# Prefetching the gather indices on the Vector engine, and a reordered first block with a shared per-tile routine on the Tensor and Scalar engines

A Trainium2 kernel in raw Bass, reviewed for correctness before it was run.

## The reference

~~~python
import numpy as np
import jax
import jax.numpy as jnp
def _softmax(x, axis=-1):
    return jax.nn.softmax(x, axis=axis)
def _gelu(x):
    return jax.nn.gelu(x, approximate=True)
def _silu(x):
    return jax.nn.silu(x)
def _sigmoid(x):
    return jax.nn.sigmoid(x)
def _layernorm(x, axis=-1, eps=1e-05):
    m = jnp.mean(x, axis=axis, keepdims=True)
    v = jnp.var(x, axis=axis, keepdims=True)
    return (x - m) / jnp.sqrt(v + eps)
def _scatter_add(tgt, idx, src, axis=0):
    return tgt.at[idx].add(src)
def _segment_sum(src, seg, n):
    return jax.ops.segment_sum(src, seg, n)
kernel_name = 'mk_dlrm_tower_d1_rec_r8_bd5c98'
def setup_inputs(seed: int=0):
    np.random.seed(seed)
    _w = jnp.asarray
    def _rec_inputs():
        import jax
        import jax.numpy as jnp
        _tk = jax.random.key(seed)
        dense_ctx = jax.random.normal(jax.random.fold_in(_tk, 190), (2048, 16), jnp.float32)
        ids = jnp.stack([jax.random.randint(jax.random.fold_in(_tk, 200 + f), (2048,), 0, v, jnp.int32) for f, v in enumerate([125000, 1250, 125000, 12500, 1250, 125000, 12500, 12500, 12500, 1000, 12500, 1250, 1000, 12500, 1250, 125000, 1000, 1000, 1250, 1250, 125000, 1250, 1250, 1000, 125000, 1250])], axis=1)
        tbl_0 = 0.05 * jax.random.normal(jax.random.fold_in(_tk, 500 + 0), (125000, 32), jnp.float32)
        tbl_1 = 0.05 * jax.random.normal(jax.random.fold_in(_tk, 500 + 1), (1250, 32), jnp.float32)
        tbl_2 = 0.05 * jax.random.normal(jax.random.fold_in(_tk, 500 + 2), (125000, 32), jnp.float32)
        tbl_3 = 0.05 * jax.random.normal(jax.random.fold_in(_tk, 500 + 3), (12500, 32), jnp.float32)
        tbl_4 = 0.05 * jax.random.normal(jax.random.fold_in(_tk, 500 + 4), (1250, 32), jnp.float32)
        tbl_5 = 0.05 * jax.random.normal(jax.random.fold_in(_tk, 500 + 5), (125000, 32), jnp.float32)
        tbl_6 = 0.05 * jax.random.normal(jax.random.fold_in(_tk, 500 + 6), (12500, 32), jnp.float32)
        tbl_7 = 0.05 * jax.random.normal(jax.random.fold_in(_tk, 500 + 7), (12500, 32), jnp.float32)
        tbl_8 = 0.05 * jax.random.normal(jax.random.fold_in(_tk, 500 + 8), (12500, 32), jnp.float32)
        tbl_9 = 0.05 * jax.random.normal(jax.random.fold_in(_tk, 500 + 9), (1000, 32), jnp.float32)
        tbl_10 = 0.05 * jax.random.normal(jax.random.fold_in(_tk, 500 + 10), (12500, 32), jnp.float32)
        tbl_11 = 0.05 * jax.random.normal(jax.random.fold_in(_tk, 500 + 11), (1250, 32), jnp.float32)
        tbl_12 = 0.05 * jax.random.normal(jax.random.fold_in(_tk, 500 + 12), (1000, 32), jnp.float32)
        tbl_13 = 0.05 * jax.random.normal(jax.random.fold_in(_tk, 500 + 13), (12500, 32), jnp.float32)
        tbl_14 = 0.05 * jax.random.normal(jax.random.fold_in(_tk, 500 + 14), (1250, 32), jnp.float32)
        tbl_15 = 0.05 * jax.random.normal(jax.random.fold_in(_tk, 500 + 15), (125000, 32), jnp.float32)
        tbl_16 = 0.05 * jax.random.normal(jax.random.fold_in(_tk, 500 + 16), (1000, 32), jnp.float32)
        tbl_17 = 0.05 * jax.random.normal(jax.random.fold_in(_tk, 500 + 17), (1000, 32), jnp.float32)
        tbl_18 = 0.05 * jax.random.normal(jax.random.fold_in(_tk, 500 + 18), (1250, 32), jnp.float32)
        tbl_19 = 0.05 * jax.random.normal(jax.random.fold_in(_tk, 500 + 19), (1250, 32), jnp.float32)
        tbl_20 = 0.05 * jax.random.normal(jax.random.fold_in(_tk, 500 + 20), (125000, 32), jnp.float32)
        tbl_21 = 0.05 * jax.random.normal(jax.random.fold_in(_tk, 500 + 21), (1250, 32), jnp.float32)
        tbl_22 = 0.05 * jax.random.normal(jax.random.fold_in(_tk, 500 + 22), (1250, 32), jnp.float32)
        tbl_23 = 0.05 * jax.random.normal(jax.random.fold_in(_tk, 500 + 23), (1000, 32), jnp.float32)
        tbl_24 = 0.05 * jax.random.normal(jax.random.fold_in(_tk, 500 + 24), (125000, 32), jnp.float32)
        tbl_25 = 0.05 * jax.random.normal(jax.random.fold_in(_tk, 500 + 25), (1250, 32), jnp.float32)
        _rk = jax.random.fold_in(_tk, 7)
        W_top1 = 0.0606339 * jax.random.normal(jax.random.fold_in(_tk, 801), (272, 512), jnp.float32)
        W_top2 = 0.0441942 * jax.random.normal(jax.random.fold_in(_tk, 802), (512, 256), jnp.float32)
        W_top3 = 0.0625 * jax.random.normal(jax.random.fold_in(_tk, 803), (256, 1), jnp.float32)
        b_top1 = jnp.zeros((512,), jnp.float32)
        b_top2 = jnp.zeros((256,), jnp.float32)
        return (dense_ctx, ids, tbl_0, tbl_1, tbl_2, tbl_3, tbl_4, tbl_5, tbl_6, tbl_7, tbl_8, tbl_9, tbl_10, tbl_11, tbl_12, tbl_13, tbl_14, tbl_15, tbl_16, tbl_17, tbl_18, tbl_19, tbl_20, tbl_21, tbl_22, tbl_23, tbl_24, tbl_25, W_top1, b_top1, W_top2, b_top2, W_top3)
    dense_ctx, ids, tbl_0, tbl_1, tbl_2, tbl_3, tbl_4, tbl_5, tbl_6, tbl_7, tbl_8, tbl_9, tbl_10, tbl_11, tbl_12, tbl_13, tbl_14, tbl_15, tbl_16, tbl_17, tbl_18, tbl_19, tbl_20, tbl_21, tbl_22, tbl_23, tbl_24, tbl_25, W_top1, b_top1, W_top2, b_top2, W_top3 = _rec_inputs()
    def _L0_rec_setup():
        import jax, jax.numpy as jnp
        import numpy as np
        M_FIELDS = 26
        H1 = 128
        H2 = 128
        BATCH = 256
        EMB_K = 32
        def _cin_layer(x_prev, x0, W, b):
            return jnp.einsum('bik,bjk,hij->bhk', x_prev, x0, W) + b[None, :, None]
        key = jax.random.key(seed)
        k0, k1, k2, k3, k4 = jax.random.split(key, 5)
        inputs = jax.random.normal(k0, (BATCH, M_FIELDS, EMB_K), dtype=jnp.float32)
        W1 = jax.random.normal(k1, (H1, M_FIELDS, M_FIELDS), dtype=jnp.float32) * 0.05
        b1 = jax.random.normal(k2, (H1,), dtype=jnp.float32) * 0.05
        W2 = jax.random.normal(k3, (H2, H1, M_FIELDS), dtype=jnp.float32) * 0.05
        b2 = jax.random.normal(k4, (H2,), dtype=jnp.float32) * 0.05
        return {'inputs': inputs, 'W1': W1, 'b1': b1, 'W2': W2, 'b2': b2}
    _L0_rec_all = _L0_rec_setup()
    _L0_rec_in = {k: v for k, v in _L0_rec_all.items() if k in ('W1', 'b1', 'W2', 'b2')}
    del _L0_rec_all
    return {'dense_ctx': dense_ctx, 'ids': ids, 'tbl_0': tbl_0, 'tbl_1': tbl_1, 'tbl_2': tbl_2, 'tbl_3': tbl_3, 'tbl_4': tbl_4, 'tbl_5': tbl_5, 'tbl_6': tbl_6, 'tbl_7': tbl_7, 'tbl_8': tbl_8, 'tbl_9': tbl_9, 'tbl_10': tbl_10, 'tbl_11': tbl_11, 'tbl_12': tbl_12, 'tbl_13': tbl_13, 'tbl_14': tbl_14, 'tbl_15': tbl_15, 'tbl_16': tbl_16, 'tbl_17': tbl_17, 'tbl_18': tbl_18, 'tbl_19': tbl_19, 'tbl_20': tbl_20, 'tbl_21': tbl_21, 'tbl_22': tbl_22, 'tbl_23': tbl_23, 'tbl_24': tbl_24, 'tbl_25': tbl_25, 'W_top1': W_top1, 'b_top1': b_top1, 'W_top2': W_top2, 'b_top2': b_top2, 'W_top3': W_top3, 'L0_rec_W1': _L0_rec_in['W1'], 'L0_rec_b1': _L0_rec_in['b1'], 'L0_rec_W2': _L0_rec_in['W2'], 'L0_rec_b2': _L0_rec_in['b2']}
def reference(dense_ctx, ids, tbl_0, tbl_1, tbl_2, tbl_3, tbl_4, tbl_5, tbl_6, tbl_7, tbl_8, tbl_9, tbl_10, tbl_11, tbl_12, tbl_13, tbl_14, tbl_15, tbl_16, tbl_17, tbl_18, tbl_19, tbl_20, tbl_21, tbl_22, tbl_23, tbl_24, tbl_25, W_top1, b_top1, W_top2, b_top2, W_top3, L0_rec_W1, L0_rec_b1, L0_rec_W2, L0_rec_b2):
    import jax
    import jax.numpy as jnp
    def _L0_rec_ref(inputs, W1, b1, W2, b2):
        import jax, jax.numpy as jnp
        import numpy as np
        M_FIELDS = 26
        H1 = 128
        H2 = 128
        BATCH = 256
        EMB_K = 32
        def _cin_layer(x_prev, x0, W, b):
            return jnp.einsum('bik,bjk,hij->bhk', x_prev, x0, W) + b[None, :, None]
        x1 = _cin_layer(inputs, inputs, W1, b1)
        x2 = _cin_layer(x1, inputs, W2, b2)
        res = jnp.concatenate([x1, x2], axis=1)
        return jnp.sum(res, axis=-1)
    e = jnp.stack([tbl_0[ids[:, 0]], tbl_1[ids[:, 1]], tbl_2[ids[:, 2]], tbl_3[ids[:, 3]], tbl_4[ids[:, 4]], tbl_5[ids[:, 5]], tbl_6[ids[:, 6]], tbl_7[ids[:, 7]], tbl_8[ids[:, 8]], tbl_9[ids[:, 9]], tbl_10[ids[:, 10]], tbl_11[ids[:, 11]], tbl_12[ids[:, 12]], tbl_13[ids[:, 13]], tbl_14[ids[:, 14]], tbl_15[ids[:, 15]], tbl_16[ids[:, 16]], tbl_17[ids[:, 17]], tbl_18[ids[:, 18]], tbl_19[ids[:, 19]], tbl_20[ids[:, 20]], tbl_21[ids[:, 21]], tbl_22[ids[:, 22]], tbl_23[ids[:, 23]], tbl_24[ids[:, 24]], tbl_25[ids[:, 25]]], axis=1)
    z = _L0_rec_ref(e, L0_rec_W1, L0_rec_b1, L0_rec_W2, L0_rec_b2)
    z = z.reshape(z.shape[0], -1)
    h = jnp.concatenate([z, dense_ctx], axis=1)
    h = jnp.maximum(h @ W_top1 + b_top1, 0.0)
    h = jnp.maximum(h @ W_top2 + b_top2, 0.0)
    y = h @ W_top3
    return y
_drawn_inputs = setup_inputs
def setup_inputs(seed=0):
    import zlib
    import numpy as np
    out = dict(_drawn_inputs(seed))
    spreads = {'b_top1': (0.0, 2.0), 'b_top2': (0.0, 0.8)}
    factors = {'tbl_0': 8.0,
     'tbl_1': 8.0,
     'tbl_2': 8.0,
     'tbl_3': 8.0,
     'tbl_4': 8.0,
     'tbl_5': 8.0,
     'tbl_6': 8.0,
     'tbl_7': 8.0,
     'tbl_8': 8.0,
     'tbl_9': 8.0,
     'tbl_10': 8.0,
     'tbl_11': 8.0,
     'tbl_12': 8.0,
     'tbl_13': 8.0,
     'tbl_14': 8.0,
     'tbl_15': 8.0,
     'tbl_16': 8.0,
     'tbl_17': 8.0,
     'tbl_18': 8.0,
     'tbl_19': 8.0,
     'tbl_20': 8.0,
     'tbl_21': 7.965,
     'tbl_22': 8.0,
     'tbl_23': 8.0,
     'tbl_24': 8.0,
     'tbl_25': 8.0,
     'L0_rec_W1': 7.993,
     'L0_rec_W2': 4.117,
     'dense_ctx': 5.896}
    for name, (base, spread) in spreads.items():
        noise = np.random.default_rng([zlib.crc32(name.encode()), seed]).standard_normal(out[name].shape)
        drawn = base * np.exp(spread * noise) if base else spread * noise
        out[name] = jnp.asarray(drawn.astype(out[name].dtype))
    for name, factor in factors.items():
        out[name] = (out[name] * factor).astype(out[name].dtype)
    return out
~~~

## The kernel before

This version passed the check below.

Parts that the change does not touch are left out, as marked.

~~~python
import concourse.bass as bass
from concourse import mybir
from contextlib import ExitStack
F32 = mybir.dt.float32
ALU = mybir.AluOpType
ACT = mybir.ActivationFunctionType
F16 = mybir.dt.float16
BF16 = mybir.dt.bfloat16
P = 128
TOKENS, FIELDS, EMB, DENSE = 2048, 26, 32, 16
H1, H2, TOP1, TOP2 = 128, 128, 512, 256
TILES = TOKENS // P
TILES_PER_BLOCK = 2
BLOCKS = TILES // TILES_PER_BLOCK
BLOCK = TILES_PER_BLOCK * P
G = P // EMB
STEPS = P // G
HALF = STEPS // 2
HALVES = 2 * TILES_PER_BLOCK
BANK_STEPS = 4
BANKS_PER_HALF = HALF // BANK_STEPS
BANKS_PER_TILE = 2 * BANKS_PER_HALF
BANKS_PER_BLOCK = TILES_PER_BLOCK * BANKS_PER_TILE
SMALL_FIELDS = (17,)
SMALL_ROWS = 1000
NSMALL = len(SMALL_FIELDS)
PER_PART = 8
SMALL_PARTS = SMALL_ROWS // PER_PART
SPLITS = 3
FIRST_SMALL = TILES_PER_BLOCK
SMALL_TILES = TILES - FIRST_SMALL
NA, NB_, NC = 9, 9, 8
A0, B0, C0 = 0, 9, 18
OFF_AB = [2 * sum(NA - x for x in range(d)) for d in range(NA)]
WITHIN_AB = NA * (NA + 1)
OFF_C = [WITHIN_AB + sum(NC - x for x in range(d)) for d in range(NC)]
WITHIN = WITHIN_AB + NC * (NC + 1) // 2
CROSS = NA * NB_
MIXED = NA + NB_
RAW_AB = CROSS + 1
SECOND = RAW_AB + MIXED
COLS = WITHIN + SECOND
ONE = FIELDS
FIELDS1 = FIELDS + 1
SECOND_FROM = 3
SECOND_FIELDS = FIELDS1 - SECOND_FROM
KEPT = NC + 1
ROW_B = NA * FIELDS
WID_B = FIELDS - B0
ROW_C = ROW_B + NB_ * WID_B
PAIRS = ROW_C + NC * NC
W = PAIRS + 1
GRAM_FIELDS = NC - 1
GRAM = GRAM_FIELDS * MIXED
ALL2 = SECOND + MIXED
ONE2, ONE1, SLOT_GRAM = NC, NC + 1, NC + 2
SLOTS = NC + 3
DENSE_PAIRS = [(a, b) for a in range(SPLITS) for b in range(SPLITS) if a + b < 2 * SPLITS - 2]
STACK = len(DENSE_PAIRS)
def build(nc, dense_ctx, ids, tables, w_top1, b_top1, w_top2, b_top2, w_top3, w1, b1, w2, b2, out):
    ctx = ExitStack()
    with ctx:
        def sb(name, shape, dt=F32):
            return ctx.enter_context(nc.sbuf_tensor(name, shape, dt))
        def sem(name):
            return ctx.enter_context(nc.semaphore(name))
        ids_all = sb("ids_all", [P, TILES, FIELDS], mybir.dt.int32)
        ids_now = sb("ids_now", [P, TILES_PER_BLOCK, FIELDS], mybir.dt.int32)
        rows = [sb(f"rows{i}", [P, FIELDS * EMB]) for i in range(2)]
        raw = sb("raw", [P, STEPS, FIELDS])
        sums_flat = sb("sums", [P, FIELDS1 * W])
        sums = sums_flat[:, :].rearrange("p (j c) -> p j c", c=W)
        pairs = [sb(f"pairs{i}", [P, HALF, COLS])[:, :, :] for i in range(2)]
        diag = [sb(f"diag{i}", [P, HALF, FIELDS1, G])[:, :, :, :] for i in range(2)]
        at = 0
        for i in range(2):
            pairs.append(sums_flat[:, at:at + HALF * COLS].rearrange("p (t c) -> p t c", c=COLS))
            at += HALF * COLS
            diag.append(sums_flat[:, at:at + HALF * FIELDS1 * G].rearrange(
# ... lines 80 to 97 left out
        bias_top2 = sb("bias_top2", [P, TOP2 // P])
        dense_rows = sb("dense_rows", [P, TILES, DENSE])
        late = sb("late", [P, max(FIELDS1 * WITHIN, 8 * BLOCK)])
        z = late[:, 0:2 * BLOCK].rearrange("p (m n) -> p m n", n=BLOCK)
# ... lines 102 to 110 left out
        dense_parts = dense_all[:, TOKENS // 2:TOKENS].bitcast(BF16).rearrange(
            "p (t s d) -> p t s d", s=STACK, d=DENSE)
        dense_w = sb("dense_w", [P, TOP1], BF16)
        identity_b = sb("identity_b", [P, P], BF16)
        y_now = sb("y_now", [1, BLOCK])
        found = sb("found", [P, SMALL_TILES, NSMALL * EMB])
        identity16 = sb("identity16", [P, P], F16)
        ids16 = sb("ids16", [P, TILES, NSMALL], F16)
        row_int = sb("row_int", [P, PER_PART], mybir.dt.int32)
        row_of = sb("row_of", [P, PER_PART])
        early = late[0:SMALL_PARTS, :]
        at = 0
        small_rows = early[:, at:at + NSMALL * PER_PART * EMB]
        at += NSMALL * PER_PART * EMB
        small_parts = early[:, at:at + NSMALL * PER_PART * SPLITS * EMB // 2].bitcast(BF16).rearrange(
            "p (f a s k) -> p f a s k", f=NSMALL, a=PER_PART, s=SPLITS)
        at += NSMALL * PER_PART * SPLITS * EMB // 2
        onehot = []
        for i in range(2):
            onehot.append(early[:, at:at + PER_PART * NSMALL * P // 2].bitcast(BF16).rearrange(
                "p (a f n) -> p a f n", f=NSMALL, n=P))
            at += PER_PART * NSMALL * P // 2
        ids_wide = dense_all[0:SMALL_PARTS, 0:SMALL_TILES * NSMALL * P // 2].bitcast(F16).rearrange(
            "p (t n) -> p t n", n=NSMALL * P)
        acc_first = [ctx.enter_context(nc.psum_tensor(f"acc_first{i}", [P, 512], F32)) for i in range(2)]
        acc_second = [ctx.enter_context(nc.psum_tensor(f"acc_second{i}", [P, 512], F32)) for i in range(2)]
        acc_z = [ctx.enter_context(nc.psum_tensor(f"acc_z{i}", [P, 512], F32)) for i in range(2)]
        acc_mlp = [ctx.enter_context(nc.psum_tensor(f"acc_mlp{i}", [P, 512], F32)) for i in range(2)]
        ring = acc_z + acc_mlp
        ids_loaded = sem("ids_loaded")
        ids_copied = sem("ids_copied")
        w1_loaded = sem("w1_loaded")
        w2_loaded = sem("w2_loaded")
        dense_loaded = sem("dense_loaded")
        small_loaded = sem("small_loaded")
        identity_ready = sem("identity_ready")
        identity_ones = sem("identity_ones")
        identity_b_ready = sem("identity_b_ready")
        consts_ready = sem("consts_ready")
        pair_w_ready = sem("pair_w_ready")
        pair_w_raw = sem("pair_w_raw")
        ring_filled = sem("ring_filled")
        ring_emptied = sem("ring_emptied")
        wide_step = sem("wide_step")
        wide_ready = sem("wide_ready")
# ... lines 156 to 158 left out
        top_split = sem("top_split")
        dense_w_loaded = sem("dense_w_loaded")
        gathered = [sem(f"gathered{i}") for i in range(2)]
        tiles_begun = sem("tiles_begun")
        rows_free = sem("rows_free")
        raw_ready = sem("raw_ready")
        half_ready = sem("half_ready")
        triples_done = sem("triples_done")
        triples_copied = sem("triples_copied")
        row_int_ready = sem("row_int_ready")
        small_consts = sem("small_consts")
        small_rows_loaded = sem("small_rows_loaded")
        small_split = sem("small_split")
# ... lines 172 to 188 left out
        SUMS_FROM = W2_FROM + len(w2_jobs)
        WIDE1_FROM = SUMS_FROM + FIELDS
        WIDE2_FROM = WIDE1_FROM + len(wide1_jobs)
        DENSE_FROM = WIDE2_FROM + len(wide2_jobs)
        JOBS = DENSE_FROM + len(dense_jobs)
        MLP_AFTER = {0: 0, 1: 1, 2: 2, 3: 3, 5: 4, BANKS_PER_TILE - 1: 5}
        assert NA == BANKS_PER_TILE + 1
        LOOK_UP_FROM = 3
        RES1, RES2 = TOP1 // P, TOP2 // P
        RESULTS = RES1 + RES2 + 1
        OWN_COPIES = 2 * (NA + NB_ + NC)
        HALF_STEPS = G + 1 + NA + NC + 1
        def pair_column(l0, d):
            return OFF_C[d] if l0 == C0 else OFF_AB[d] + (NB_ - d) * (l0 == B0)
        def pair_run(c0, num, row, wid, n, d):
            return sums[:, c0:c0 + num, row + d:row + d + (wid + 1) * (n - d - 1) + 1:wid + 1]
        def through(i, q, each, more=0):
            return i * (TILES_PER_BLOCK * each) + (q * each + more)
        def columns(q):
            q %= TILES_PER_BLOCK
            return slice(P * q, P * (q + 1))
        def wait_for(eng, semaphore, value):
            if not isinstance(value, int) or value > 0:
                eng.wait_ge(semaphore, value)
        block = ctx.enter_context(nc.Block())
        @block.sync
        def _(sp):
            by_lane = ids.rearrange("(n t g) f -> g t n f", g=G, t=STEPS)
            for g in range(G):
                sp.dma_start(ids_all[EMB * g:EMB * (g + 1), :, :], by_lane[g]).then_inc(ids_loaded, 16)
            for n, f in enumerate(SMALL_FIELDS):
                sp.dma_start(small_rows[:, PER_PART * EMB * n:PER_PART * EMB * (n + 1)],
                             tables[f].rearrange("(p a) k -> p (a k)", a=PER_PART)).then_inc(small_rows_loaded, 16)
            sp.dma_start(w2_rows, w2).then_inc(w2_loaded, 16)
            sp.dma_start(w1_rows[:, :], w1.rearrange("i l m -> i (l m)")).then_inc(w1_loaded, 16)
            sp.dma_start(pair_w[:, PAIRS:W], b1.rearrange("(p o) -> p o", o=1)).then_inc(w1_loaded, 16)
            sp.dma_start(dense_rows[:, :, :], dense_ctx.rearrange("(n p) d -> p n d", p=P)).then_inc(
                dense_loaded, 16)
            for dst, src in (
                (bias[:, 0:1], b1.rearrange("(p o) -> p o", o=1)),
                (bias[:, 1:2], b2.rearrange("(p o) -> p o", o=1)),
                (bias_top1[:, :], b_top1.rearrange("(m p) -> p m", p=P)),
# ... lines 231 to 235 left out
            ):
                sp.dma_start(dst, src, allow_slow_non_contiguous=True).then_inc(small_loaded, 16)
            def store_y(t):
                sp.wait_ge(mlp_copied, (t + 1) * RESULTS)
                sp.dma_start(out.rearrange("n o -> o n")[:, P * t:P * (t + 1)],
                             y_now[:, columns(t)]).then_inc(y_stored, 16)
            for t in range(TILES):
                cols = columns(t)
                sp.wait_ge(triples_copied, 2 * BANKS_PER_TILE * (t + 1))
                for c in range(GRAM_FIELDS):
                    sp.dma_start(gram[MIXED * c:MIXED * (c + 1), cols],
                                 trip2[RAW_AB:RAW_AB + MIXED, c, cols]).then_inc(gram_ready, 16)
                sp.dma_start(trip2[SECOND:ALL2, NC, cols],
                             trip2[RAW_AB:RAW_AB + MIXED, NC - 1, cols]).then_inc(gram_ready, 16)
                if t == 0:
                    sp.wait_ge(top_split, 2 * SPLITS - 1)
                    for n, (_a, b) in enumerate(DENSE_PAIRS):
                        sp.dma_start(dense_w[DENSE * n:DENSE * (n + 1), :], top_parts[:, b, :]).then_inc(dense_w_loaded, 16)
                else:
                    store_y(t - 1)
            store_y(TILES - 1)
            sp.wait_ge(y_stored, 16 * TILES)
        @block.gpsimd
        def _(pool):
            nc.gpsimd.memset(identity[:, :], 1.0).then_inc(identity_ones, 1)
            pool.wait_ge(identity_ones, 1)
            nc.gpsimd.affine_select(out=identity[:, :], in_=identity[:, :], compare_op=ALU.is_equal,
                                    fill=0.0, base=0, pattern=[[-1, P]],
                                    channel_multiplier=1).then_inc(identity_ready, 1)
            nc.gpsimd.iota(row_int[:, :], pattern=[[1, PER_PART]], base=0,
                           channel_multiplier=PER_PART).then_inc(row_int_ready, 1)
            pool.wait_ge(ids_loaded, 16 * G)
            def gather_block(i, fields):
                for q in range(TILES_PER_BLOCK):
                    wait_for(pool, rows_free, i * TILES_PER_BLOCK + (q - 1))
                    nc.gpsimd.tensor_copy(ids_now[:, q, :], ids_all[:, i * TILES_PER_BLOCK + q, :]).then_inc(
                        ids_copied, 1)
                    pool.wait_ge(ids_copied, i * TILES_PER_BLOCK + (q + 1))
                    pool.sem_inc(tiles_begun, 1)
                    for f in fields:
                        nc.gpsimd.indirect_dma_start(
                            out=rows[q % 2][:, EMB * f:EMB * (f + 1)], out_offset=None, in_=tables[f],
                            in_offset=bass.IndirectOffsetOnAxis(ids_now[:, q, f:f + 1], 0),
                        ).then_inc(gathered[q % 2], 16)
            gather_block(0, range(FIELDS))
            with pool.Fori(1, BLOCKS) as i:
                gather_block(i, [f for f in range(FIELDS) if f not in SMALL_FIELDS])
        @block.vector
        def _(dve):
            def set_diag(n):
                for h in (n, n + 1):
                    nc.vector.memset(diag[h].rearrange("p t j g -> p (t j g)").bitcast(BF16), 0.0).then_inc(consts_ready, 1)
                dve.wait_ge(consts_ready, 1 + n * (1 + G) + 2)
                for h in (n, n + 1):
                    for g in range(G):
                        nc.vector.memset(diag[h][EMB * g:EMB * (g + 1), :, ONE, g], 1.0).then_inc(consts_ready, 1)
                dve.wait_ge(consts_ready, 1 + (n + 2) * (1 + G))
            def set_ones(n):
                for h in (n, n + 1):
                    nc.vector.memset(pairs[h][:, :, WITHIN + CROSS:WITHIN + RAW_AB], 1.0).then_inc(ones_ready, 1)
                dve.wait_ge(ones_ready, n + 2)
            dve.wait_ge(row_int_ready, 1)
            nc.vector.tensor_copy(row_of[:, :], row_int[:, :]).then_inc(small_consts, 1)
            dve.wait_ge(identity_ready, 1)
            nc.vector.tensor_copy(identity16[:, :], identity[:, :]).then_inc(small_consts, 1)
            nc.vector.tensor_copy(identity_b[:, :], identity[:, :]).then_inc(identity_b_ready, 1)
            dve.wait_ge(ids_loaded, 16 * G)
            for n, f in enumerate(SMALL_FIELDS):
                nc.vector.tensor_copy(ids16[:, :, n], ids_all[:, :, f]).then_inc(small_consts, 1)
            nc.vector.memset(wide2[:, :, :], 0.0).then_inc(consts_ready, 1)
            set_diag(0)
            dve.wait_ge(w1_loaded, 32)
            lm = w1_rows[:, :].rearrange("p (l m) -> p l m", m=FIELDS)
            ml = w1_rows[:, :].rearrange("p (m l) -> p l m", l=FIELDS)
            for l0, n, wid, at in ((A0, NA, FIELDS, 0), (B0, NB_, WID_B, ROW_B), (C0, NC, NC, ROW_C)):
                m0 = FIELDS - wid
                nc.vector.tensor_tensor(
                    pair_w[:, at:at + n * wid].rearrange("p (l m) -> p l m", m=wid),
                    lm[:, l0:l0 + n, m0:FIELDS], ml[:, l0:l0 + n, m0:FIELDS], ALU.add).then_inc(pair_w_raw, 1)
            dve.wait_ge(pair_w_raw, 3)
            for l0, n, wid, at in ((A0, NA, FIELDS, 0), (B0, NB_, WID_B, ROW_B), (C0, NC, NC, ROW_C)):
# ... lines 317 to 328 left out
            def make_weights():
                dve.wait_ge(ring_emptied, WIDE1_FROM)
                settle()
                def strided(first, stride, n, lo, num, by):
# ... lines 333 to 377 left out
                dve.wait_ge(small_loaded, 16 * 8)
                nc.vector.tensor_scalar(bias[:, :], bias[:, :], float(EMB), None, ALU.mult).then_inc(wide_ready, 1)
            def split_small():
                dve.wait_ge(small_rows_loaded, 16 * NSMALL)
                left = small_rows.rearrange("p (f a k) -> p f a k", f=NSMALL, a=PER_PART)
                for n in range(SPLITS):
                    nc.vector.tensor_copy(small_parts[:, :, :, n, :], left).then_inc(small_split, 1)
                    dve.wait_ge(small_split, 2 * n + 1)
                    if n < SPLITS - 1:
                        nc.vector.tensor_tensor(left, left, small_parts[:, :, :, n, :],
                                                ALU.subtract).then_inc(small_split, 1)
                        dve.wait_ge(small_split, 2 * n + 2)
            def split_dense():
                dve.wait_ge(dense_loaded, 16)
                at = 0
                for a in range(SPLITS):
# ... lines 394 to 402 left out
                    at += num
            def split_top():
                dve.wait_ge(small_loaded, 16 * 8)
                for b in range(SPLITS):
# ... lines 407 to 415 left out
                    nc.vector.tensor_scalar(onehot[n % 2][:, a, :, :].rearrange("p f n -> p (f n)"),
                                            ids_wide[:, n, :], row_of[0:SMALL_PARTS, a:a + 1], None,
                                            ALU.is_equal).then_inc(onehot_ready, 1)
            def add_parts(n):
                dve.wait_ge(small_done, n + 1)
                nc.vector.tensor_reduce(
                    found[:, n, :].rearrange("p (f k) -> p f k", f=NSMALL),
                    acc_first[n % 2][:, 0:NSMALL * SPLITS * EMB].rearrange(
                        "p (f s k) -> p f k s", f=NSMALL, s=SPLITS),
                    mybir.AxisListType.X, ALU.add).then_inc(small_copied, 1)
            def product_tile(i, q, first=False):
                dve.wait_ge(gathered[q], i * (16 * (FIELDS - NSMALL)) + 16 * FIELDS)
                if not first:
                    n = i * TILES_PER_BLOCK + (q - FIRST_SMALL)
                    f = SMALL_FIELDS[0]
                    nc.vector.tensor_copy(rows[q][:, EMB * f:EMB * (f + NSMALL)],
                                          found[:, n, :]).then_inc(found_copied, 1)
                    dve.wait_ge(found_copied, n + 1)
                wait_for(dve, half_ready, i * (HALVES * HALF_STEPS) + 2 * q * HALF_STEPS)
                nc.vector.transpose(raw[:, :, :].rearrange("p t f -> p f t"),
                                    rows[q % 2][:, :].rearrange("p (f t) -> p f t", t=EMB)
                                    ).then_inc(raw_ready, 1)
                dve.wait_ge(raw_ready, i * TILES_PER_BLOCK + (q + 1))
                dve.sem_inc(rows_free, 1)
                for h in range(2):
                    x = raw[:, HALF * h:HALF * (h + 1), :]
                    ab = x[:, :, A0:C0].rearrange("p t (s l) -> p t s l", s=2)
                    half = 2 * q + h
                    dst = pairs[half]
                    wait_for(dve, triples_done, i * BANKS_PER_BLOCK + (BANKS_PER_HALF * (half + 1) - BANKS_PER_BLOCK))
                    for g in range(G):
                        lanes = slice(EMB * g, EMB * (g + 1))
                        nc.vector.tensor_copy(diag[half][lanes, :, 0:FIELDS, g], x[lanes]).then_inc(half_ready, 1)
                    nc.vector.tensor_copy(dst[:, :, WITHIN + RAW_AB:COLS], x[:, :, A0:C0]).then_inc(half_ready, 1)
# ... lines 450 to 462 left out
            split_small()
            dve.wait_ge(ring_emptied, W2_FROM)
            for n in range(SMALL_TILES + 1):
                if n < SMALL_TILES:
                    find_rows(n)
                if n >= 1:
                    add_parts(n - 1)
            dve.wait_ge(ring_filled, SUMS_FROM)
            set_ones(0)
            product_tile(0, 0, first=True)
            make_weights()
            dve.wait_ge(wide_own, OWN_COPIES)
            set_diag(2)
            set_ones(2)
            product_tile(0, 1, first=True)
            split_dense()
            split_top()
            with dve.Fori(1, BLOCKS) as i:
                for q in range(TILES_PER_BLOCK):
                    product_tile(i, q)
        @block.tensor
        def _(pe):
            pe.wait_ge(identity_ready, 1)
            def take_bank(n):
                if n >= len(ring):
                    pe.wait_ge(ring_emptied, n - len(ring) + 1)
                return ring[n % len(ring)]
            def look_up(n):
                pe.wait_ge(onehot_ready, (n + 1) * PER_PART)
                wait_for(pe, small_copied, n - 1)
                for f in range(NSMALL):
                    for a in range(PER_PART):
                        ins = nc.tensor.matmul(
                            acc_first[n % 2][:, SPLITS * EMB * f:SPLITS * EMB * (f + 1)], onehot[n % 2][:, a, f, :],
                            small_parts[:, f, a].rearrange("p s k -> p (s k)"),
                            start=(a == 0), stop=(a == PER_PART - 1))
                ins.then_inc(small_done, 1)
            pe.wait_ge(small_consts, 2 + NSMALL)
            for n, job in enumerate(ids_jobs):
                bank = take_bank(n)
                for x, t in enumerate(job):
                    for f in range(NSMALL):
                        at = P * (NSMALL * x + f)
                        ins = nc.tensor.matmul(
                            bank[0:SMALL_PARTS, at:at + P],
                            ids16[:, FIRST_SMALL + t, f:f + 1].broadcast_to([P, SMALL_PARTS]),
                            identity16[:, :], start=True, stop=True)
                ins.then_inc(ring_filled, 1)
            pe.wait_ge(w2_loaded, 16)
            for n, job in enumerate(w2_jobs):
                bank = take_bank(W2_FROM + n)
                for x, j in enumerate(job):
                    ins = nc.tensor.transpose(bank[:, P * x:P * (x + 1)], w2_rows[:, :, j], identity[:, :])
                ins.then_inc(ring_filled, 1)
            pe.wait_ge(pair_w_ready, 3)
            for j in range(FIELDS):
                bank = take_bank(SUMS_FROM + j)
                pe.wait_ge(ring_emptied, W2_FROM + j // 4 + 1)
                nc.tensor.matmul(bank[:, 0:W], w2_t[:, j, :], pair_w[:, :], start=True, stop=True).then_inc(
                    ring_filled, 1)
                if LOOK_UP_FROM <= j < LOOK_UP_FROM + SMALL_TILES:
                    look_up(j - LOOK_UP_FROM)
            def weights_by_feature():
                pe.wait_ge(wide_ready, 1)
                pe.wait_ge(wide_own, OWN_COPIES)
                for n, job in enumerate(wide1_jobs):
                    bank = take_bank(WIDE1_FROM + n)
# ... lines 530 to 532 left out
                for n, job in enumerate(wide2_jobs):
# ... lines 534 to 536 left out
                    ins.then_inc(ring_filled, 1)
                pe.wait_ge(ring_emptied, DENSE_FROM)
                pe.wait_ge(small_loaded, 16 * 8)
            def dense_by_feature():
                pe.wait_ge(dense_split, 2 * SPLITS - 1)
                pe.wait_ge(identity_b_ready, 1)
                for n, job in enumerate(dense_jobs):
                    if n >= 2:
                        pe.wait_ge(ring_emptied, DENSE_FROM + n - 1)
                    for x, t in enumerate(job):
                        ins = nc.tensor.matmul(acc_mlp[n % 2][:, P * x:P * (x + 1)],
                                               dense_parts[:, t, :, :].rearrange("p s d -> p (s d)"),
                                               identity_b[:, :], start=True, stop=True)
                    ins.then_inc(ring_filled, 1)
            def triple_banks(i, n):
                half, s = divmod(n, BANKS_PER_HALF)
                if s == 0:
                    pe.wait_ge(half_ready, i * (HALVES * HALF_STEPS) + HALF_STEPS * (half + 1))
                wait_for(pe, triples_copied, i * (2 * BANKS_PER_BLOCK) + 2 * (n - 1))
                for x in range(BANK_STEPS):
                    t = BANK_STEPS * s + x
# ... lines 558 to 566 left out
                ins.then_inc(triples_done, 1)
            def layer_sums(i, q):
                cols = columns(q)
                pe.wait_ge(triples_copied, through(i, q + 1, 2 * BANKS_PER_TILE))
                for j in range(FIELDS):
                    nc.tensor.matmul(acc_z[1][:, cols], weights1[0:WITHIN, j, :], trip1[0:WITHIN, j, cols],
# ... lines 573 to 576 left out
                nc.tensor.matmul(acc_z[1][:, cols], weights2[0:SECOND, ONE2, :], trip2[0:SECOND, NC, cols],
                                 start=False, stop=True).then_inc(z_done, 1)
                pe.wait_ge(gram_ready, through(i, q + 1, 16 * NC))
                nc.tensor.matmul(acc_z[0][:, cols], weights1[0:WITHIN, ONE, :], trip1[0:WITHIN, ONE, cols],
                                 start=True, stop=False)
                nc.tensor.matmul(acc_z[0][:, cols], weights2[0:GRAM, SLOT_GRAM, :], gram[0:GRAM, cols],
                                 start=False, stop=False)
                nc.tensor.matmul(acc_z[0][:, cols], weights2[0:ALL2, ONE1, :], trip2[0:ALL2, NC, cols],
                                 start=False, stop=True).then_inc(z_done, 1)
            def mlp_result(i, q, r):
                cols = columns(q)
                def copied(n):
                    return through(i, q, RESULTS, n)
                acc = acc_mlp[r % 2]
                if r < RES1:
                    if r == 0:
                        pe.wait_ge(z_copied, through(i, q, 2, 2))
                    wait_for(pe, mlp_copied, copied(max(r - 1, 0)))
                    chunk = slice(P * r, P * (r + 1))
                    nc.tensor.matmul(acc[:, cols], top1[:, 0, chunk], z[:, 0, cols], start=True, stop=False)
                    nc.tensor.matmul(acc[:, cols], top1[:, 1, chunk], z[:, 1, cols], start=False, stop=False)
                    ins = nc.tensor.matmul(acc[:, cols], dense_w[:, chunk],
                                           dense_t[:, bass.ds(through(i, q, P), P)], start=False, stop=True)
                elif r < RES1 + RES2:
                    pe.wait_ge(mlp_copied, copied(RES1))
                    m = r - RES1
                    for k in range(RES1):
                        ins = nc.tensor.matmul(acc[:, cols], top2[:, k, P * m:P * (m + 1)], hid1[:, k, cols],
                                               start=(k == 0), stop=(k == RES1 - 1))
                else:
                    pe.wait_ge(mlp_copied, copied(RES1 + RES2))
                    for k in range(RES2):
                        ins = nc.tensor.matmul(acc[0:1, cols], top3[:, k:k + 1], hid2[:, k, cols],
                                               start=(k == 0), stop=(k == RES2 - 1))
                ins.then_inc(mlp_done, 1)
            pe.wait_ge(small_copied, SMALL_TILES)
            for n in range(BANKS_PER_TILE):
                triple_banks(0, n)
            weights_by_feature()
            layer_sums(0, 0)
            for n in range(BANKS_PER_TILE, BANKS_PER_BLOCK):
                triple_banks(0, n)
            dense_by_feature()
            pe.wait_ge(ring_emptied, JOBS)
            pe.wait_ge(dense_w_loaded, 16 * STACK)
            for r in range(RESULTS - 1):
                mlp_result(0, 0, r)
            layer_sums(0, 1)
            mlp_result(0, 0, RESULTS - 1)
            with pe.Fori(1, BLOCKS) as i:
                for q in range(TILES_PER_BLOCK):
                    for n in range(BANKS_PER_TILE):
                        triple_banks(i, BANKS_PER_TILE * q + n)
                        if n in MLP_AFTER:
                            mlp_result(i, q - 1, MLP_AFTER[n])
                    layer_sums(i, q)
                    mlp_result(i, q - 1, RESULTS - 1)
            for r in range(RESULTS):
                mlp_result(BLOCKS, -1, r)
        @block.scalar
        def _(act):
            def filled(n):
                act.wait_ge(ring_filled, n + 1)
                return ring[n % len(ring)]
            for n, job in enumerate(ids_jobs):
                bank = filled(n)
                nc.scalar.copy(ids_wide[:, job[0]:job[-1] + 1, :],
                               bank[0:SMALL_PARTS, 0:NSMALL * P * len(job)].rearrange("p (t n) -> p t n", n=NSMALL * P)
                               ).then_inc(ring_emptied, 1)
            for n, job in enumerate(w2_jobs):
                bank = filled(W2_FROM + n)
                nc.scalar.copy(w2_t[:, job[0]:job[-1] + 1, :],
                               bank[:, 0:P * len(job)].rearrange("p (j h) -> p j h", h=P)).then_inc(ring_emptied, 1)
            for j in range(FIELDS):
                bank = filled(SUMS_FROM + j)
                nc.scalar.copy(sums[:, j, :], bank[:, 0:W]).then_inc(ring_emptied, 1)
            def weights_by_feature():
                for n, job in enumerate(wide1_jobs):
                    bank = filled(WIDE1_FROM + n)
                    nc.scalar.copy(weights1[0:WITHIN, job[0]:job[-1] + 1, :],
                                   bank[0:WITHIN, 0:P * len(job)].rearrange("p (j h) -> p j h", h=P)
                                   ).then_inc(ring_emptied, 1)
                for n, job in enumerate(wide2_jobs):
                    bank = filled(WIDE2_FROM + n)
                    nc.scalar.copy(weights2[0:GRAM, job[0]:job[-1] + 1, :],
                                   bank[0:GRAM, 0:P * len(job)].rearrange("p (j h) -> p j h", h=P)
                                   ).then_inc(ring_emptied, 1)
                act.wait_ge(small_loaded, 16 * 8)
            def dense_by_feature():
                for n in range(len(dense_jobs)):
                    act.wait_ge(ring_filled, DENSE_FROM + n + 1)
                    nc.scalar.copy(dense_t[:, 4 * P * n:4 * P * (n + 1)], acc_mlp[n % 2][:, :]).then_inc(ring_emptied, 1)
            def await_sums():
                act.wait_ge(small_done, SMALL_TILES)
                act.wait_ge(ring_emptied, WIDE1_FROM)
                act.wait_ge(wide_step, 1)
            def own_weights(d):
                for l0, n, row, wid in ((A0, NA, 0, FIELDS), (B0, NB_, ROW_B, WID_B), (C0, NC, ROW_C, NC)):
                    if d < n:
                        at = pair_column(l0, d)
                        for c0, num in ((l0, n), (ONE, 1)):
                            nc.scalar.copy(wide1[:, c0:c0 + num, at:at + n - d],
                                           pair_run(c0, num, row, wid, n, d)).then_inc(wide_own, 1)
            def copy_triples(i, n):
                q, first = divmod(n, BANKS_PER_TILE)
                if first == 0:
                    wait_for(act, z_done, through(i, q, 2, -2))
                act.wait_ge(triples_done, i * BANKS_PER_BLOCK + (n + 1))
                tokens = slice(BANK_STEPS * G * n, BANK_STEPS * G * (n + 1))
                nc.scalar.copy(
# ... lines 687 to 693 left out
                ).then_inc(triples_copied, 1)
            def copy_sums(i, q):
                cols = columns(q)
                for n, m in enumerate((1, 0)):
                    act.wait_ge(z_done, through(i, q, 2, n + 1))
                    nc.scalar.activation(z[:, m, cols], acc_z[m][:, cols], ACT.Identity,
                                         bias=bias[:, m:m + 1]).then_inc(z_copied, 1)
            def copy_result(i, q, r):
                cols = columns(q)
                act.wait_ge(mlp_done, through(i, q, RESULTS, r + 1))
                if r < RES1:
                    ins = nc.scalar.activation(hid1[:, r, cols], acc_mlp[r % 2][:, cols], ACT.Relu,
                                               bias=bias_top1[:, r:r + 1])
                elif r < RES1 + RES2:
                    m = r - RES1
                    ins = nc.scalar.activation(hid2[:, m, cols], acc_mlp[r % 2][:, cols], ACT.Relu,
                                               bias=bias_top2[:, m:m + 1])
                else:
                    wait_for(act, y_stored, through(i, q, 16))
                    ins = nc.scalar.copy(y_now[:, cols], acc_mlp[r % 2][0:1, cols])
                ins.then_inc(mlp_copied, 1)
            await_sums()
            own_weights(0)
            for n in range(BANKS_PER_TILE):
                copy_triples(0, n)
                own_weights(n + 1)
            weights_by_feature()
            copy_sums(0, 0)
            for n in range(BANKS_PER_TILE, BANKS_PER_BLOCK):
                copy_triples(0, n)
            dense_by_feature()
            for r in range(RESULTS - 1):
                copy_result(0, 0, r)
            copy_sums(0, 1)
            copy_result(0, 0, RESULTS - 1)
            with act.Fori(1, BLOCKS) as i:
                for q in range(TILES_PER_BLOCK):
                    for n in range(BANKS_PER_TILE):
                        copy_triples(i, BANKS_PER_TILE * q + n)
                        if n in MLP_AFTER:
                            copy_result(i, q - 1, MLP_AFTER[n])
                    copy_sums(i, q)
                    copy_result(i, q - 1, RESULTS - 1)
            for r in range(RESULTS):
                copy_result(BLOCKS, -1, r)
_INS = (["dense_ctx", "ids"] + [f"tbl_{f}" for f in range(FIELDS)]
        + ["W_top1", "b_top1", "W_top2", "b_top2", "W_top3", "L0_rec_W1", "L0_rec_b1", "L0_rec_W2", "L0_rec_b2"])
def kernel(**inputs):
    import numpy as _np
    import concourse.bacc as _bacc
    from concourse import mybir as _mybir
    from concourse.bass_utils import run_bass_kernel_spmd as _run
    nc = _bacc.Bacc("TRN2", target_bir_lowering=False, num_devices=1)
    arrays, args = {}, []
    for name in _INS:
        a = _np.ascontiguousarray(inputs[name])
        arrays[f"in_{name}"] = a
        args.append(nc.dram_tensor(f"in_{name}", a.shape, _mybir.dt.from_np(a.dtype), kind="ExternalInput").ap())
    y = nc.dram_tensor("out_y", (TOKENS, 1), _mybir.dt.float32, kind="ExternalOutput").ap()
# ... lines 753 to 756 left out
~~~

## The change

The change takes the per-tile index copy off the GpSimd queue. The Vector engine now refills `ids_now` with the next block's ids as soon as a tile's gathers have landed, and `ids_all` gets two zeroed tiles so that the last block's prefetch stays in range. The splits of the dense features and top weights move ahead of the second tile's products. With them in place, the second tile can run the same interleaved schedule of triples and MLP results as the steady loop, through a shared `tile(i, q)` on both the Tensor and Scalar engines.

~~~diff
--- before.py
+++ after.py
@@ -63,9 +63,9 @@
         def sb(name, shape, dt=F32):
             return ctx.enter_context(nc.sbuf_tensor(name, shape, dt))
         def sem(name):
             return ctx.enter_context(nc.semaphore(name))
-        ids_all = sb("ids_all", [P, TILES, FIELDS], mybir.dt.int32)
+        ids_all = sb("ids_all", [P, TILES + TILES_PER_BLOCK, FIELDS], mybir.dt.int32)
         ids_now = sb("ids_now", [P, TILES_PER_BLOCK, FIELDS], mybir.dt.int32)
         rows = [sb(f"rows{i}", [P, FIELDS * EMB]) for i in range(2)]
         raw = sb("raw", [P, STEPS, FIELDS])
         sums_flat = sb("sums", [P, FIELDS1 * W])
@@ -138,8 +138,10 @@
         acc_mlp = [ctx.enter_context(nc.psum_tensor(f"acc_mlp{i}", [P, 512], F32)) for i in range(2)]
         ring = acc_z + acc_mlp
         ids_loaded = sem("ids_loaded")
         ids_copied = sem("ids_copied")
+        ids_padded = sem("ids_padded")
+        first_ids = sem("first_ids")
         w1_loaded = sem("w1_loaded")
         w2_loaded = sem("w2_loaded")
         dense_loaded = sem("dense_loaded")
         small_loaded = sem("small_loaded")
@@ -214,9 +216,9 @@
         @block.sync
         def _(sp):
             by_lane = ids.rearrange("(n t g) f -> g t n f", g=G, t=STEPS)
             for g in range(G):
-                sp.dma_start(ids_all[EMB * g:EMB * (g + 1), :, :], by_lane[g]).then_inc(ids_loaded, 16)
+                sp.dma_start(ids_all[EMB * g:EMB * (g + 1), 0:TILES, :], by_lane[g]).then_inc(ids_loaded, 16)
             for n, f in enumerate(SMALL_FIELDS):
                 sp.dma_start(small_rows[:, PER_PART * EMB * n:PER_PART * EMB * (n + 1)],
                              tables[f].rearrange("(p a) k -> p (a k)", a=PER_PART)).then_inc(small_rows_loaded, 16)
             sp.dma_start(w2_rows, w2).then_inc(w2_loaded, 16)
@@ -266,18 +268,21 @@
                            channel_multiplier=PER_PART).then_inc(row_int_ready, 1)
             pool.wait_ge(ids_loaded, 16 * G)
             def gather_block(i, fields):
                 for q in range(TILES_PER_BLOCK):
-                    wait_for(pool, rows_free, i * TILES_PER_BLOCK + (q - 1))
-                    nc.gpsimd.tensor_copy(ids_now[:, q, :], ids_all[:, i * TILES_PER_BLOCK + q, :]).then_inc(
-                        ids_copied, 1)
-                    pool.wait_ge(ids_copied, i * TILES_PER_BLOCK + (q + 1))
+                    wait_for(pool, rows_free, through(i, q, 1, -1))
+                    if isinstance(i, int):
+                        pool.wait_ge(first_ids, q + 1)
+                    else:
+                        pool.wait_ge(ids_copied, through(i, q, 1, -1))
                     pool.sem_inc(tiles_begun, 1)
                     for f in fields:
                         nc.gpsimd.indirect_dma_start(
                             out=rows[q % 2][:, EMB * f:EMB * (f + 1)], out_offset=None, in_=tables[f],
                             in_offset=bass.IndirectOffsetOnAxis(ids_now[:, q, f:f + 1], 0),
                         ).then_inc(gathered[q % 2], 16)
+            for q in range(TILES_PER_BLOCK):
+                nc.gpsimd.tensor_copy(ids_now[:, q, :], ids_all[:, q, :]).then_inc(first_ids, 1)
             gather_block(0, range(FIELDS))
             with pool.Fori(1, BLOCKS) as i:
                 gather_block(i, [f for f in range(FIELDS) if f not in SMALL_FIELDS])
         @block.vector
@@ -298,11 +303,12 @@
             nc.vector.tensor_copy(row_of[:, :], row_int[:, :]).then_inc(small_consts, 1)
             dve.wait_ge(identity_ready, 1)
             nc.vector.tensor_copy(identity16[:, :], identity[:, :]).then_inc(small_consts, 1)
             nc.vector.tensor_copy(identity_b[:, :], identity[:, :]).then_inc(identity_b_ready, 1)
+            nc.vector.memset(ids_all[:, TILES:TILES + TILES_PER_BLOCK, :], 0).then_inc(ids_padded, 1)
             dve.wait_ge(ids_loaded, 16 * G)
             for n, f in enumerate(SMALL_FIELDS):
-                nc.vector.tensor_copy(ids16[:, :, n], ids_all[:, :, f]).then_inc(small_consts, 1)
+                nc.vector.tensor_copy(ids16[:, :, n], ids_all[:, 0:TILES, f]).then_inc(small_consts, 1)
             nc.vector.memset(wide2[:, :, :], 0.0).then_inc(consts_ready, 1)
             set_diag(0)
             dve.wait_ge(w1_loaded, 32)
             lm = w1_rows[:, :].rearrange("p (l m) -> p l m", m=FIELDS)
@@ -424,8 +430,11 @@
                         "p (f s k) -> p f k s", f=NSMALL, s=SPLITS),
                     mybir.AxisListType.X, ALU.add).then_inc(small_copied, 1)
             def product_tile(i, q, first=False):
                 dve.wait_ge(gathered[q], i * (16 * (FIELDS - NSMALL)) + 16 * FIELDS)
+                dve.wait_ge(ids_padded, 1)
+                nc.vector.tensor_copy(ids_now[:, q, :], ids_all[:, through(i, q, 1, TILES_PER_BLOCK), :]).then_inc(
+                    ids_copied, 1)
                 if not first:
                     n = i * TILES_PER_BLOCK + (q - FIRST_SMALL)
                     f = SMALL_FIELDS[0]
                     nc.vector.tensor_copy(rows[q][:, EMB * f:EMB * (f + NSMALL)],
@@ -473,11 +482,11 @@
             make_weights()
             dve.wait_ge(wide_own, OWN_COPIES)
             set_diag(2)
             set_ones(2)
+            split_top()
+            split_dense()
             product_tile(0, 1, first=True)
-            split_dense()
-            split_top()
             with dve.Fori(1, BLOCKS) as i:
                 for q in range(TILES_PER_BLOCK):
                     product_tile(i, q)
         @block.tensor
@@ -608,30 +617,28 @@
                     for k in range(RES2):
                         ins = nc.tensor.matmul(acc[0:1, cols], top3[:, k:k + 1], hid2[:, k, cols],
                                                start=(k == 0), stop=(k == RES2 - 1))
                 ins.then_inc(mlp_done, 1)
+            def tile(i, q):
+                for n in range(BANKS_PER_TILE):
+                    triple_banks(i, BANKS_PER_TILE * q + n)
+                    if n in MLP_AFTER:
+                        if isinstance(i, int) and n == 0:
+                            pe.wait_ge(ring_emptied, JOBS)
+                            pe.wait_ge(dense_w_loaded, 16 * STACK)
+                        mlp_result(i, q - 1, MLP_AFTER[n])
+                layer_sums(i, q)
+                mlp_result(i, q - 1, RESULTS - 1)
             pe.wait_ge(small_copied, SMALL_TILES)
             for n in range(BANKS_PER_TILE):
                 triple_banks(0, n)
             weights_by_feature()
             layer_sums(0, 0)
-            for n in range(BANKS_PER_TILE, BANKS_PER_BLOCK):
-                triple_banks(0, n)
             dense_by_feature()
-            pe.wait_ge(ring_emptied, JOBS)
-            pe.wait_ge(dense_w_loaded, 16 * STACK)
-            for r in range(RESULTS - 1):
-                mlp_result(0, 0, r)
-            layer_sums(0, 1)
-            mlp_result(0, 0, RESULTS - 1)
+            tile(0, 1)
             with pe.Fori(1, BLOCKS) as i:
                 for q in range(TILES_PER_BLOCK):
-                    for n in range(BANKS_PER_TILE):
-                        triple_banks(i, BANKS_PER_TILE * q + n)
-                        if n in MLP_AFTER:
-                            mlp_result(i, q - 1, MLP_AFTER[n])
-                    layer_sums(i, q)
-                    mlp_result(i, q - 1, RESULTS - 1)
+                    tile(i, q)
             for r in range(RESULTS):
                 mlp_result(BLOCKS, -1, r)
         @block.scalar
         def _(act):
@@ -711,30 +718,27 @@
                 else:
                     wait_for(act, y_stored, through(i, q, 16))
                     ins = nc.scalar.copy(y_now[:, cols], acc_mlp[r % 2][0:1, cols])
                 ins.then_inc(mlp_copied, 1)
+            def tile(i, q):
+                for n in range(BANKS_PER_TILE):
+                    copy_triples(i, BANKS_PER_TILE * q + n)
+                    if n in MLP_AFTER:
+                        copy_result(i, q - 1, MLP_AFTER[n])
+                copy_sums(i, q)
+                copy_result(i, q - 1, RESULTS - 1)
             await_sums()
             own_weights(0)
             for n in range(BANKS_PER_TILE):
                 copy_triples(0, n)
                 own_weights(n + 1)
             weights_by_feature()
             copy_sums(0, 0)
-            for n in range(BANKS_PER_TILE, BANKS_PER_BLOCK):
-                copy_triples(0, n)
             dense_by_feature()
-            for r in range(RESULTS - 1):
-                copy_result(0, 0, r)
-            copy_sums(0, 1)
-            copy_result(0, 0, RESULTS - 1)
+            tile(0, 1)
             with act.Fori(1, BLOCKS) as i:
                 for q in range(TILES_PER_BLOCK):
-                    for n in range(BANKS_PER_TILE):
-                        copy_triples(i, BANKS_PER_TILE * q + n)
-                        if n in MLP_AFTER:
-                            copy_result(i, q - 1, MLP_AFTER[n])
-                    copy_sums(i, q)
-                    copy_result(i, q - 1, RESULTS - 1)
+                    tile(i, q)
             for r in range(RESULTS):
                 copy_result(BLOCKS, -1, r)
 _INS = (["dense_ctx", "ids"] + [f"tbl_{f}" for f in range(FIELDS)]
         + ["W_top1", "b_top1", "W_top2", "b_top2", "W_top3", "L0_rec_W1", "L0_rec_b1", "L0_rec_W2", "L0_rec_b2"])
~~~

## The check

The check is the build for the chip, then a run in the instruction-level simulator with its race detector on. The run must end, and the outputs must be finite and agree with the reference within bounds. The ways it can end:

A. it passes
B. a data race: two accesses to the same memory (SBUF, PSUM or DRAM) that nothing orders, a PSUM bank conflict among them
C. a semaphore race: a wait that different increments can meet, or an increment or clear that is not ordered with a wait and can change what the wait sees
D. deadlock or hang: instructions wait on each other for ever, whether the build finds the cycle, the simulator stops, or the run times out
E. NaN or inf turns up in an output or on the way
F. wrong values: finite, but they differ from the reference by more than the check allows
G. a read of memory that was never written or still holds another tile's data, or an access out of bounds
H. the build refuses the kernel: no space, an operand or instruction that the hardware rules do not allow, or a check of the builder such as low-precision accumulation
I. the chip stops the program with an error

## The review, before the run

**`ids_now`, write after read.** The Vector engine now overwrites `ids_now[:, q, :]` inside `product_tile`. The copy follows `dve.wait_ge(gathered[q], i * (16 * (FIELDS - NSMALL)) + 16 * FIELDS)`. Block 0 issues 26 gathers, giving 416, and each later block issues 25, giving 816 for i=1. Those totals are exactly what has been issued, so every gather that used those indices is complete. The next block's gathers cannot add to `gathered[q]` before Pool sees the new `ids_copied`. While slot 0 is rewritten, Pool may still read slot 1, but those bytes are disjoint.

**`ids_now`, read after write.** `product_tile(i, q)` makes increment number 2i+q+1 of `ids_copied`. Pool at (i, q) waits for `through(i, q, 1, -1)` = 2i+q-1, which is the increment of `product_tile(i-1, q)`. That tile copied index 2(i-1)+q+2 = 2i+q, the right tile. For example, i=1, q=0 waits for 1 and finds tile 2. All increments come from one in-order engine.

**Block 0.** Pool makes two copies with `first_ids` and waits for `q + 1` before each set of gathers. The partial wait for 1 is met by the first of two in-order Pool increments. The `z_done` waits already use this pattern.

**`ids_all`.** The largest index is 14+1+2 = 17 in 18 tiles. Tiles 16 and 17 are zeroed and guarded by `dve.wait_ge(ids_padded, 1)`. The load is narrowed to `0:TILES`, so the memset and the DMA do not overlap. The `ids16` copy is narrowed as well, so shapes agree. The padded ids reach `ids_now` in the last block and are never gathered. An int32 copy on the Vector engine is exact for ids below 2^24, and these are below 125000.

**`rows` reuse.** The `rows_free` wait keeps its value, 2i+q-1. No cycle arises, because Pool depends only on the previous block's Vector work.

**Moved splits.** `split_top` and `split_dense` now precede `product_tile(0, 1)`. In block 0 that tile's visible waits are on gathers and the Vector engine's own counts. Its `triples_done` thresholds are 12-16 and 16-16, so both are skipped. The move therefore loses no visible ordering against the Tensor or Scalar engine. `dense_parts` occupies the upper half of `dense_all`, clear of `ids_wide`, which ends at column 896. Where `top_parts` lives is not shown. Memory that the Tensor engine still reads, or that the loop rewrites, would already have conflicted in the old order.

**Tensor and Scalar prologue.** Both engines now run `dense_by_feature()` and then `tile(0, 1)`. The dense jobs need `dense_split` at 5, which no longer sits behind the second tile's products. Before result 0 the Tensor engine waits for `ring_emptied` at `JOBS` and for `dense_w_loaded` at 128. The Sync engine issues those loads after `triples_copied` reaches 16 and `top_split` reaches 5, and both come earlier.

The sequences match pairwise: bank 8, result 0, bank 9, result 1, and so on. Bank 10 needs `triples_copied` at 18, which the copy of bank 8 supplies. Result 2 needs one `mlp_copied`, and results 4 and 5 need four. This is the steady loop's schedule.

`store_y(0)` waits for seven results. The seventh follows `layer_sums(0, 1)`, whose `gram_ready` value of 256 comes from DMAs issued before that store, so there is no cycle.

**PSUM.** `acc_mlp` passes from dense jobs to results through the `JOBS` wait. `layer_sums(0, 1)` waits for 32 triple copies, and the last 16 of those follow `copy_sums(0, 0)` on the Scalar engine. No bank has two open groups.

**`late`.** `z`, `hid1` and `hid2` overlay earlier scratch. They are still written only after Tensor results that follow `weights_by_feature`.

**Numerics.** The arithmetic is unchanged.

**Least trust.** The hidden aliases around the split buffers, and SBUF space: `ids_all` grows by 208 bytes per partition in a crowded layout. The integer memset should be accepted.

Chances: A 0.89, B 0.03, C 0.01, D 0.02, E 0.005, F 0.015, G 0.005, H 0.02, I 0.005.

Forecast: A

## The result

The version passed the check.

## An earlier try

An earlier version of this change failed with a semaphore race:

~~~text
SemaphoreRace: DVE (I-798) increments semaphore 101:ids_copied from 2 to 3 and is not ordered after Pool (I-345)'s wait for it >= 2, which can be met by Pool (I-263) (incremented it to 2) and also by this update: on hardware the wait may pass after either.
~~~

From that version to this one:

~~~diff
--- before.py
+++ after.py
@@ -134,18 +134,19 @@
             "p (t n) -> p t n", n=NSMALL * P)
         acc_first = [ctx.enter_context(nc.psum_tensor(f"acc_first{i}", [P, 512], F32)) for i in range(2)]
         acc_second = [ctx.enter_context(nc.psum_tensor(f"acc_second{i}", [P, 512], F32)) for i in range(2)]
         acc_z = [ctx.enter_context(nc.psum_tensor(f"acc_z{i}", [P, 512], F32)) for i in range(2)]
         acc_mlp = [ctx.enter_context(nc.psum_tensor(f"acc_mlp{i}", [P, 512], F32)) for i in range(2)]
         ring = acc_z + acc_mlp
         ids_loaded = sem("ids_loaded")
         ids_copied = sem("ids_copied")
         ids_padded = sem("ids_padded")
+        first_ids = sem("first_ids")
         w1_loaded = sem("w1_loaded")
         w2_loaded = sem("w2_loaded")
         dense_loaded = sem("dense_loaded")
         small_loaded = sem("small_loaded")
         identity_ready = sem("identity_ready")
         identity_ones = sem("identity_ones")
         identity_b_ready = sem("identity_b_ready")
         consts_ready = sem("consts_ready")
         pair_w_ready = sem("pair_w_ready")
@@ -263,27 +264,30 @@
             nc.gpsimd.affine_select(out=identity[:, :], in_=identity[:, :], compare_op=ALU.is_equal,
                                     fill=0.0, base=0, pattern=[[-1, P]],
                                     channel_multiplier=1).then_inc(identity_ready, 1)
             nc.gpsimd.iota(row_int[:, :], pattern=[[1, PER_PART]], base=0,
                            channel_multiplier=PER_PART).then_inc(row_int_ready, 1)
             pool.wait_ge(ids_loaded, 16 * G)
             def gather_block(i, fields):
                 for q in range(TILES_PER_BLOCK):
                     wait_for(pool, rows_free, through(i, q, 1, -1))
-                    pool.wait_ge(ids_copied, through(i, q, 1, 1))
+                    if isinstance(i, int):
+                        pool.wait_ge(first_ids, q + 1)
+                    else:
+                        pool.wait_ge(ids_copied, through(i, q, 1, -1))
                     pool.sem_inc(tiles_begun, 1)
                     for f in fields:
                         nc.gpsimd.indirect_dma_start(
                             out=rows[q % 2][:, EMB * f:EMB * (f + 1)], out_offset=None, in_=tables[f],
                             in_offset=bass.IndirectOffsetOnAxis(ids_now[:, q, f:f + 1], 0),
                         ).then_inc(gathered[q % 2], 16)
             for q in range(TILES_PER_BLOCK):
-                nc.gpsimd.tensor_copy(ids_now[:, q, :], ids_all[:, q, :]).then_inc(ids_copied, 1)
+                nc.gpsimd.tensor_copy(ids_now[:, q, :], ids_all[:, q, :]).then_inc(first_ids, 1)
             gather_block(0, range(FIELDS))
             with pool.Fori(1, BLOCKS) as i:
                 gather_block(i, [f for f in range(FIELDS) if f not in SMALL_FIELDS])
         @block.vector
         def _(dve):
             def set_diag(n):
                 for h in (n, n + 1):
                     nc.vector.memset(diag[h].rearrange("p t j g -> p (t j g)").bitcast(BF16), 0.0).then_inc(consts_ready, 1)
                 dve.wait_ge(consts_ready, 1 + n * (1 + G) + 2)
~~~

## Which parts matter

Each of these was run through the same check:

- the change without its part at lines 218 to 273 (from `sp.dma_start(ids_all[EMB * g:EMB * (g + 1), :, :], by_lane[g]).then_in`) of the kernel before: was refused by the build ("AssertionError: in_.size() = 13312, out.size() = 14976 in_.shape = (32, 16, 26), out.shape = (32, 18, 26) /   line 756, in kernel: build(nc, args[0], args[1], args[2:2 + FIELDS], *args[2 + FIELDS:], y) /   line 216, in build: @block.sync")
- the change without its part at lines 280 to 304 (from `gather_block(0, range(FIELDS))`) of the kernel before: was refused by the build ("AssertionError: tensor_copy free size mismatch: AP[0] has 16 elements per partition, AP[1] has 18 elements per partition /   line 754, in kernel: build(nc, args[0], args[1], args[2:2 + FIELDS], *args[2 + FIELDS:], y) /   line 286, in build: @block.vector")
- the change without its part at lines 612 to 633 (from `pe.wait_ge(small_copied, SMALL_TILES)`) of the kernel before: deadlocked ("DeadlockException: Deadlock detected! / simulate(): machine quiescent with 64 timeline(s) still parked — deadlock: /   core 0 I-1171: parked on SemWait { wait: SyncWait { sync_type: semaphore, id: 129, ant_name: Some("triples_done"), wait_mode: sem_ge_reg, wait_value: None, wait_reg: Some("DVE_tmp_1168") }, receive_overhead_ns: 7 }")

## Why

**One incrementing engine per id semaphore.** This is the place the earlier try decides. There, Pool's two first copies and the Vector engine's refills both incremented `ids_copied`, and Pool waited for `through(i, q, 1, 1)`, which is 2i+q+1. That equals 2 only at i=0, q=1. By then Pool has issued the gathers of slot 0, so `product_tile(0, 0)` may finish its gather wait and increment the same semaphore. The wait for 2 can then be met without proof that Pool's second copy has finished, and the tool reported that either engine's increment can meet it.

Now `first_ids` counts only Pool's copies and `ids_copied` only the Vector engine's. The Vector increment that follows the one waited for is still not ordered after Pool's wait. It comes from the same engine in order, though, so reaching a value implies that the earlier refill was done.

**The new offset.** Pool at tile T = 2i+q waits for `through(i, q, 1, -1)` = T-1. Increment T-1 comes from `product_tile` of tile T-2, whose copy reads ids tile T. Keeping the old offset would ask for T+1 increments, whose last comes from tile T itself. In Pool's code the wait stands before tile T's gathers. In the Vector code the copy stands after the wait for those gathers. By the code that would hang; not run.

**Overwriting `ids_now`.** The copy follows `dve.wait_ge(gathered[q], i * (16 * (FIELDS - NSMALL)) + 16 * FIELDS)`. That gives 416 for block 0 and 816 for block 1, the full number issued. A copy placed above this wait would race with gathers still using the indices; not run.

**Shapes.** The largest prefetched index is 14+1+2 = 17, inside 18 tiles. Two runs with a part left out were refused by the build: one had 13312 elements against 14976 in the id load, the other 16 against 18 in the `ids16` copy. They show that both narrowings are needed. They stopped before simulation, so they say nothing about the Pool waits, `first_ids` copies or memset near those lines.

**Tensor and Scalar order must move together.** The third run decides this. Without the Tensor part, the Tensor engine has `triple_banks(0, 8)` to `triple_banks(0, 15)` in code order before `dense_by_feature()`. The Scalar engine has `dense_by_feature()` before `copy_triples(0, 8)`.

Bank 10 waits for `triples_copied` at 18, while banks 0 to 7 supply 16. The Scalar engine waits for the first dense `ring_filled`, which the Tensor engine issues only after bank 15. Each waits for the other. The printed waiter is the Vector engine on `triples_done`. By count it would stop wanting 12 after ten banks; the register's value is not printed.

With the change, both engines run `dense_by_feature()` and then the same `tile(0, 1)` sequence.

**`acc_mlp` hand-over.** For tile 0 the `mlp_copied` wait of results 0 and 1 is zero and is skipped. Only `pe.wait_ge(ring_emptied, JOBS)` keeps them off banks the Scalar engine may still be copying for the dense jobs. The guard `isinstance(i, int) and n == 0` places it before result 0. Without it the two engines could meet in one bank; not run.

**Not settled.** No run isolates the `JOBS` guard, the zeroed pad, or the move of `split_top()` and `split_dense()`. By the visible lines, leaving the splits in place would delay the dense jobs, the `dense_w` loads and what follows them, and no cycle shows. Aliases in the omitted lines rest on the pass alone.

## On a chip

No run on a chip is shown. The Vector engine now copies int32 ids, and the Trainium skill's page "VectorE: DVE Perf Modes" states that integers are computed in fp32 and are exact only below 2^24, which ids under 125000 satisfy. Whether the prefetch and the reordered first block save time on the chip rests on nothing shown.

## The review in hindsight

The forecast was right. Two steps decided it. For `ids_copied` the review numbered the increments, matched them to the tile each one delivers, and added "All increments come from one in-order engine", which is the property the earlier try lacked. For the first block it matched the Tensor and Scalar sequences bank by bank, down to "Bank 10 needs `triples_copied` at 18", the count at which, by the code, the Tensor engine stops in the run without the Tensor part.

It could have said more on one point. It named the `JOBS` wait for `acc_mlp`, but not that the `mlp_copied` waits of results 0 and 1 are zero there, which makes `JOBS` the only guard. Its statement that `hid1` and `hid2` overlay earlier scratch rests on lines that are not printed and was given as fact.

## What to carry to other kernels

When a refill moves to another engine and the initial fill stays behind, give that fill its own semaphore: if two engines increment one count, a wait can be met by the wrong one, as the earlier try showed. Recompute the wait offset as well, by numbering the increments and naming the tile each delivers. When one engine's sequence is reordered, lay it beside its partner's and check the shallowest buffer between them; changing only the Scalar side deadlocked here. A build refusal over shapes proves nothing about semaphores in the same hunk.
